# Splitting the three-term matmul products into separately gated passes, and reordering tensor, scalar and GpSimd work with matching PSUM bank turns

A Trainium2 kernel in raw Bass, reviewed for correctness before it was run.

## The reference

~~~python
import numpy as np
import jax
import jax.numpy as jnp
def _softmax(x, axis=-1):
    return jax.nn.softmax(x, axis=axis)
def _gelu(x):
    return jax.nn.gelu(x, approximate=True)
def _silu(x):
    return jax.nn.silu(x)
def _sigmoid(x):
    return jax.nn.sigmoid(x)
def _layernorm(x, axis=-1, eps=1e-05):
    m = jnp.mean(x, axis=axis, keepdims=True)
    v = jnp.var(x, axis=axis, keepdims=True)
    return (x - m) / jnp.sqrt(v + eps)
def _scatter_add(tgt, idx, src, axis=0):
    return tgt.at[idx].add(src)
def _segment_sum(src, seg, n):
    return jax.ops.segment_sum(src, seg, n)
kernel_name = 'mk_seq_preln_d1_jaxref_r4_5ae320'
def setup_inputs(seed: int=0):
    np.random.seed(seed)
    _w = jnp.asarray
    def _L0_attn_setup():
        import jax, jax.numpy as jnp
        import numpy as np
        B, N, DIM, H, DH = (1, 512, 256, 16, 64)
        EPS = 0.001
        def _split_heads(t):
            b, n, _ = t.shape
            return t.reshape(b, n, H, DH).transpose(0, 2, 1, 3)
        key = jax.random.key(seed)
        ks = jax.random.split(key, 6)
        x = jax.random.normal(ks[0], (B, N, DIM), dtype=jnp.float32)
        scale = 1.0 / np.sqrt(DIM)
        Wq = jax.random.normal(ks[1], (DIM, H * DH), dtype=jnp.float32) * scale
        Wk = jax.random.normal(ks[2], (DIM, H * DH), dtype=jnp.float32) * scale
        Wv = jax.random.normal(ks[3], (DIM, H * DH), dtype=jnp.float32) * scale
        Wo = jax.random.normal(ks[4], (H * DH, DIM), dtype=jnp.float32) * (1.0 / np.sqrt(H * DH))
        bo = jax.random.normal(ks[5], (DIM,), dtype=jnp.float32) * 0.01
        return {'x': x, 'Wq': Wq, 'Wk': Wk, 'Wv': Wv, 'Wo': Wo, 'bo': bo}
    _L0_attn_in = _L0_attn_setup()
    def _L0_ffn_setup():
        import jax, jax.numpy as jnp
        import numpy as np
        BLOCK = 16
        _GRID = jnp.array([0.0, 0.5, 1.0, 1.5, 2.0, 3.0, 4.0, 6.0], dtype=jnp.float32)
        _MID = jnp.array([0.25, 0.75, 1.25, 1.75, 2.5, 3.5, 5.0], dtype=jnp.float32)
        def fp4_quant_dequant(x):
            shape = x.shape
            xb = x.reshape(shape[:-1] + (shape[-1] // BLOCK, BLOCK))
            scale = jnp.max(jnp.abs(xb), axis=-1, keepdims=True) / 6.0
            scale = jnp.maximum(scale, jnp.float32(1e-12))
            xn = xb / scale
            idx = jnp.searchsorted(_MID, jnp.abs(xn))
            q = _GRID[idx] * jnp.sign(xn) * scale
            return q.reshape(shape)
        def fp4_linear(x, w):
            xq = fp4_quant_dequant(x)
            wq = fp4_quant_dequant(w)
            return jnp.einsum('bsk,nk->bsn', xq, wq)
        key = jax.random.key(seed)
        k1, k2, k3, k4 = jax.random.split(key, 4)
        H, I = (256, 704)
        x = jax.random.normal(k1, (4, 1024, H), dtype=jnp.float32)
        w_gate = jax.random.normal(k2, (I, H), dtype=jnp.float32) * 0.02
        w_up = jax.random.normal(k3, (I, H), dtype=jnp.float32) * 0.02
        w_down = jax.random.normal(k4, (H, I), dtype=jnp.float32) * 0.02
        return {'x': x, 'w_gate': w_gate, 'w_up': w_up, 'w_down': w_down}
    _L0_ffn_in = _L0_ffn_setup()
    _d = {'L0_attn_x': _L0_attn_in['x'], 'L0_attn_Wq': _L0_attn_in['Wq'], 'L0_attn_Wk': _L0_attn_in['Wk'], 'L0_attn_Wv': _L0_attn_in['Wv'], 'L0_attn_Wo': _L0_attn_in['Wo'], 'L0_attn_bo': _L0_attn_in['bo'], 'L0_ffn_w_gate': _L0_ffn_in['w_gate'], 'L0_ffn_w_up': _L0_ffn_in['w_up'], 'L0_ffn_w_down': _L0_ffn_in['w_down']}
    _x0 = _d['L0_attn_x']
    _d['L0_attn_x'] = jax.random.normal(jax.random.fold_in(jax.random.key(seed), 1), (16, 512, 256), dtype=_x0.dtype)
    del _x0
    return _d
def reference(L0_attn_x, L0_attn_Wq, L0_attn_Wk, L0_attn_Wv, L0_attn_Wo, L0_attn_bo, L0_ffn_w_gate, L0_ffn_w_up, L0_ffn_w_down):
    def _L0_attn_ref(x, Wq, Wk, Wv, Wo, bo):
        import jax, jax.numpy as jnp
        import numpy as np
        B, N, DIM, H, DH = (1, 512, 256, 16, 64)
        EPS = 0.001
        def _split_heads(t):
            b, n, _ = t.shape
            return t.reshape(b, n, H, DH).transpose(0, 2, 1, 3)
        b, n, _ = x.shape
        q = _split_heads(x @ Wq)
        k = _split_heads(x @ Wk)
        v = _split_heads(x @ Wv)
        q = jax.nn.relu(q) + EPS
        k = jax.nn.relu(k) + EPS
        k_cumsum = jnp.cumsum(k, axis=2)
        context = jnp.cumsum(jnp.einsum('bhnd,bhne->bhnde', k, v), axis=2)
        D_inv = 1.0 / jnp.einsum('bhnd,bhnd->bhn', k_cumsum, q)
        attn = jnp.einsum('bhnd,bhnde,bhn->bhne', q, context, D_inv)
        attn = attn.transpose(0, 2, 1, 3).reshape(b, n, H * DH)
        return attn @ Wo + bo
    def _L0_ffn_ref(x, w_gate, w_up, w_down):
        import jax, jax.numpy as jnp
        import numpy as np
        BLOCK = 16
        _GRID = jnp.array([0.0, 0.5, 1.0, 1.5, 2.0, 3.0, 4.0, 6.0], dtype=jnp.float32)
        _MID = jnp.array([0.25, 0.75, 1.25, 1.75, 2.5, 3.5, 5.0], dtype=jnp.float32)
        def fp4_quant_dequant(x):
            shape = x.shape
            xb = x.reshape(shape[:-1] + (shape[-1] // BLOCK, BLOCK))
            scale = jnp.max(jnp.abs(xb), axis=-1, keepdims=True) / 6.0
            scale = jnp.maximum(scale, jnp.float32(1e-12))
            xn = xb / scale
            idx = jnp.searchsorted(_MID, jnp.abs(xn))
            q = _GRID[idx] * jnp.sign(xn) * scale
            return q.reshape(shape)
        def fp4_linear(x, w):
            xq = fp4_quant_dequant(x)
            wq = fp4_quant_dequant(w)
            return jnp.einsum('bsk,nk->bsn', xq, wq)
        gate = fp4_linear(x, w_gate)
        y = fp4_linear(x, w_up)
        h = jax.nn.silu(gate) * y
        return fp4_linear(h, w_down)
    x = L0_attn_x
    x = x + _L0_attn_ref(_layernorm(x, axis=-1), L0_attn_Wq, L0_attn_Wk, L0_attn_Wv, L0_attn_Wo, L0_attn_bo)
    x = x + _L0_ffn_ref(_layernorm(x, axis=-1), L0_ffn_w_gate, L0_ffn_w_up, L0_ffn_w_down)
    return x
_drawn_inputs = setup_inputs
def setup_inputs(seed=0):
    import zlib
    import numpy as np
    out = dict(_drawn_inputs(seed))
    spreads = {}
    factors = {'L0_attn_bo': 5.269}
    for name, (base, spread) in spreads.items():
        noise = np.random.default_rng([zlib.crc32(name.encode()), seed]).standard_normal(out[name].shape)
        drawn = base * np.exp(spread * noise) if base else spread * noise
        out[name] = jnp.asarray(drawn.astype(out[name].dtype))
    for name, factor in factors.items():
        out[name] = (out[name] * factor).astype(out[name].dtype)
    return out
~~~

## The kernel before

This version passed the check below.

Parts that the change does not touch are left out, as marked.

~~~python
from contextlib import ExitStack
import concourse.bass as bass
from concourse import mybir
ALU = mybir.AluOpType
ACT = mybir.ActivationFunctionType
AX = mybir.AxisListType
F32 = mybir.dt.float32
F32R = mybir.dt.float32r
I32 = mybir.dt.int32
BF16 = mybir.dt.bfloat16
P = 128
HALF = 2
FP4_BLOCK = 16
QK_EPS = 0.001
LN_EPS = 1e-5
EXPONENT_BITS = 0x7F800000
MAGIC = 1.5 * 2.0 ** 22
HALFWAY_DOWN = 1.0 + 2.0 ** -22
SCALE_FLOOR = 1e-12
SQUARE_SCALE = 2.0 ** 11 / 6.0 ** 0.5
SQUARE_SHIFT = 341.0 * 2.0 ** 14
TIE_DOWN = 1.0 - 2.0 ** -22
class Banks:
    def __init__(self, table):
        self.table = table
        self.last = {}
    def take(self, pe, key, seq, sem, value):
        k = self.table[key]
        if k in self.last:
            was, count, at = self.last[k]
            pe.wait_ge(was, count(at))
        self.last[k] = (sem, value, seq)
        return k
def in_turn(keys, banks):
    return {key: n % banks for n, key in enumerate(keys)}
def build_program(nc, x, Wq, Wk, Wv, Wo, bo, w_gate, w_up, w_down, out):
    SEQS, N, DIM = x.shape
    INNER = Wq.shape[1]
    FFN = w_gate.shape[0]
    DH = 64
    HEADS = INNER // DH
    PAIRS = HEADS // 2
    CHUNKS = N // P
    UNITS = CHUNKS // HALF
    ALL_CHUNKS = SEQS * CHUNKS
    ALL_HALVES = SEQS * UNITS
    KD = DIM // P
    KI = INNER // P
    KF = -(-FFN // P)
    FPAD = KF * P
    FH = FFN // 2
    VW = DH + 1
    XB, HB = DIM // FP4_BLOCK, FFN // FP4_BLOCK
    HALF_PAIRS = PAIRS // 2
    HALF_COLS = HALF_PAIRS * VW
    HQ_GROUPS = [(0, 4), (4, KF)]
# ... lines 57 to 59 left out
    with ExitStack() as ctx:
        def sb(name, shape, dt=F32):
            return ctx.enter_context(nc.sbuf_tensor(name, shape, dt))
        def sem(name):
            return ctx.enter_context(nc.semaphore(name))
# ... lines 65 to 112 left out
        banks_all = ctx.enter_context(nc.psum_tensor("bank", [P, 8, 512], F32))
# ... lines 114 to 154 left out
        def side_by_side(name, c, n):
            k = bank_of[name, c, n]
            assert bank_of[name, c, n + 1] == k + 1
            return banks_all[:, k:k + 2, 0:HALF_COLS]
        def exists(n, count):
            return 0 <= n < count
        def run_steps(step):
            for seq in range(SEQS):
                for c in range(CHUNKS):
                    step(seq, c)
            for c in range(2):
                step(SEQS, c)
        keys = []
        for c in range(CHUNKS):
            odd, update = c % 2 == 1, c < CHUNKS - 1
            keys += [("x", c, 0)] * (not odd) + [("scores", c, n) for n in range(4)]
            keys += [("k", c, n) for n in range(2) if update]
            keys += [("v", c, n) for n in range(2)] + [("av", c, n) for n in range(4)]
            keys += [("kv", c, n) for n in range(2) if update] + [("xq", c, 0)]
            for n in range(2):
                keys += [("qk", c, 2 * n), ("qk", c, 2 * n + 1)] * odd + [("hq", c, n)]
            for n in range(2):
                keys += [("gate_up", c, 2 * n), ("gate_up", c, 2 * n + 1), ("attn", c, n)]
            keys += [("qk", c, n) for n in range(4, PAIRS) if odd] + [("down", c, 0), ("wo", c, 0)]
        QK_ORDER = [0, 4, 1, 5, 2, 6, 3, 7]
        first = [("x", "first", 0)] + [("v", "first", n) for n in range(2 * HALF)]
        first += [("qk", "first", n) for n in range(PAIRS)]
        first += [("w", "first", n) for n in range(2 * KD + KF)]
        spread = []
        for key in keys:
            if key[0] in ("av", "kv") and key[2] % 2 == 0 and len(spread) % 8 == 7:
                spread.append(("none", len(spread), 0))
            spread.append(key)
        spread += [("none", len(spread) + k, 0) for k in range(-len(spread) % 8)]
        bank_of = {**in_turn(first, 8), **in_turn(spread, 8)}
        def probs_slot(head):
            return (head // 8 * 2 + head % 2) * 4 + head % 8 // 2
        ffn_jobs = [(which, j, 2 * DIM) for which in ("gate", "up") for j in range(KF // 2)]
        GATE_UP_JOBS = len(ffn_jobs)
        ffn_jobs += [("down", r, FFN) for r in range(KD)]
        JOBS_AT = {"before": (0, 1), (0, "attend"): (2, 3), (0, "end"): (4, 5), (1, "attend"): (6,),
# ... lines 196 to 230 left out
        def _(sp):
# ... lines 232 to 242 left out
            def load_attn_weight(n):
                sp.dma_start(attn_weights[n][0], rows[n]).then_inc(attn_w_loaded[n], 16)
            def load_ffn_weight(n):
                which, j, _ = ffn_jobs[n]
# ... lines 247 to 257 left out
                else:
                    sp.wait_ge(cleared, 1)
                    rest = FFN - (2 * j + 1) * P
                    sp.dma_start(pair[:, 0, :], w[2 * j * P:(2 * j + 1) * P, :]).then_inc(loaded, 16)
                    sp.dma_start(pair[0:rest, 1, :], w[(2 * j + 1) * P:FFN, :]).then_inc(loaded, 16)
            for n in range(3):
                load_attn_weight(n)
# ... lines 265 to 272 left out
            def step(b, c):
                g, u = CHUNKS * b + c, UNITS * b + c // 2
                if c % 2 == 1 and exists(u + 2, ALL_HALVES):
                    load_x(u + 2, c // 2)
                if exists(g - 2, ALL_CHUNKS):
                    sp.wait_ge(out_ready, g - 1)
                    sp.dma_start(out_chunks[g - 2], out_sb[:, c % 2, :]).then_inc(out_stored[c % 2], 16)
            run_steps(step)
            for k in range(2):
                sp.wait_ge(out_stored[k], 16 * ALL_CHUNKS // 2)
        @block.tensor
        def _(pe):
            banks = Banks(bank_of)
            def product3(dst, lhs, rhs, k_tiles, lhs_at, rhs_at):
                last = None
                for kt in range(k_tiles):
                    for n, (i, j) in enumerate(((0, 0), (0, 1), (1, 0))):
                        last = pe.matmul(dst, lhs_at(lhs[i], kt), rhs_at(rhs[j], kt),
                                         start=(kt == 0 and n == 0), stop=(kt == k_tiles - 1 and n == 2))
                return last
            def turn_x(b, c, u):
                pe.wait_ge(xn_ready, u + 1)
                k = banks.take(pe, ("x", c, 0), b, xT_ready, lambda b: (UNITS * b + c // 2 + 2) if c != "first" else 1)
                for kt in range(KD):
                    for t in range(HALF):
                        last = pe.transpose(turn[k][:, kt * HALF + t, :], xn[:, t, kt * P:(kt + 1) * P], ident[:])
                last.then_inc(xT_turned, 1)
            def project_v(b, c, u, t, first=0):
                pe.wait_ge(xT_ready, u + 1)
                for n in range(2):
                    k = banks.take(pe, ("v", c, first + n), b, v_ready,
                                   lambda b, n=n: 4 * (UNITS * b + c // 2 + 1) + 2 * t + n + 1 if c != "first"
                                   else 2 * t + n + 1)
                    product3(bank[k][:], (xT_hi, xT_lo), (wv_hi, wv_lo), KD,
                             lambda w, kt: w[:, kt, t * P:(t + 1) * P],
                             lambda w, kt: w[:, kt, n * 512:(n + 1) * 512]).then_inc(v_projected, 1)
            def project_qk(b, c, u, n0, n1):
                pe.wait_ge(xT_ready, u + 1)
                for n in range(n0, n1):
                    k = banks.take(pe, ("qk", c, n), b, qk_relu,
                                   lambda b, n=n: PAIRS * (UNITS * b + c // 2 + 1) + n + 1 if c != "first" else n + 1)
                    for s in range(2):
                        at = (2 * QK_ORDER[n] + s) * P
                        last = product3(bank[k][:, s * HALF * P:(s + 1) * HALF * P], (wqk_hi, wqk_lo),
                                        (xT_hi, xT_lo), KD, lambda w, kt: w[:, kt, at:at + P],
                                        lambda w, kt: w[:, kt, :])
                    last.then_inc(qk_projected, 1)
            def scores(b, c, g, u):
                t = c % 2
                for n in range(HEADS // 8):
                    pe.wait_ge(qk_ready, PAIRS * u + 4 * (n + 1))
                    to = [banks.take(pe, ("scores", c, 2 * n + odd), b, probs_ready,
                                        lambda b, m=2 * n + odd: 4 * (CHUNKS * b + c) + m + 1) for odd in range(2)]
                    for k in range(4):
                        for odd in range(2):
                            rows = slice(DH * odd, DH * odd + DH)
                            pair = 4 * n + k
                            last = pe.matmul(bank[to[odd]][:, k * P:(k + 1) * P],
                                             qkT[rows, PAIRS + pair, t * P:(t + 1) * P],
                                             qkT[rows, pair, t * P:(t + 1) * P], start=True, stop=True)
                    last.then_inc(scores_done, 2)
            def turn_k(b, c):
                t = c % 2
                for n in range(2):
                    k = banks.take(pe, ("k", c, n), b, k_ready, lambda b, n=n: 2 * ((CHUNKS - 1) * b + c) + n + 1)
                    for j in range(4):
                        last = pe.transpose(turn[k][:, j, :], qkT[:, PAIRS + 4 * n + j, t * P:(t + 1) * P], ident[:])
                    last.then_inc(k_turned, 1)
            def attend(b, c, g, u):
                pe.wait_ge(v_ready, 4 * (u + 1))
                if c:
                    pe.wait_ge(state_ready, (CHUNKS - 1) * b + c)
                v = v1[c // 2]
                to = [[banks.take(pe, ("av", c, 2 * half + odd), b, attn_ready,
                                  lambda b, half=half: 2 * (CHUNKS * b + c) + half + 1) for odd in range(2)]
                      for half in range(2)]
                for half in range(2):
                    pe.wait_ge(probs_ready, 4 * g + 2 * half + 2)
                    for j in range(HALF_PAIRS):
                        for odd in range(2):
                            head = 2 * (HALF_PAIRS * half + j) + odd
                            for th in range(2):
                                last = pe.matmul(bank[to[half][odd]][th * DH:th * DH + DH, j * VW:(j + 1) * VW],
                                                 probs[:, probs_slot(head), th * DH:th * DH + DH],
                                                 v[:, c % 2, head, :],
                                                 start=j == 0, stop=c == 0, skip_group_check=True)
                    if c == 0:
                        last.then_inc(av_done, 1)
                if c:
                    for half in range(2):
                        for j in range(HALF_PAIRS):
                            pair = HALF_PAIRS * half + j
                            for odd in range(2):
                                rows = slice(DH * odd, DH * odd + DH)
                                for th in range(2):
                                    at = c % 2 * P + th * DH
                                    last = pe.matmul(bank[to[half][odd]][th * DH:th * DH + DH, j * VW:(j + 1) * VW],
                                                     qkT[rows, pair, at:at + DH], state[rows, pair, :],
                                                     start=False, stop=True, skip_group_check=True)
                        last.then_inc(av_done, 1)
            def update_state(b, c):
                pe.wait_ge(k_ready, 2 * ((CHUNKS - 1) * b + c + 1))
                v = v1[c // 2]
                for n in range(2):
                    k = banks.take(pe, ("kv", c, n), b, state_ready, lambda b: (CHUNKS - 1) * b + c + 1)
                    for j in range(HALF_PAIRS):
                        pair = HALF_PAIRS * n + j
                        for odd in range(2):
                            last = pe.matmul(bank[k][DH * odd:DH * odd + DH, j * VW:(j + 1) * VW],
                                             k_tok[:, pair * P + DH * odd:pair * P + DH * odd + DH],
                                             v[:, c % 2, 2 * pair + odd, :],
                                             start=j == 0, stop=True, skip_group_check=True)
                last.then_inc(kv_done, 1)
            def turn_attn(b, c, g, n):
                pe.wait_ge(attn_ready, 2 * (g + 1))
                k = banks.take(pe, ("attn", c, n), b, attnT_ready, lambda b: 2 * (CHUNKS * b + c) + n + 1)
                for j in range(4):
                    last = pe.transpose(turn[k][:, j, :], attn[:, (4 * n + j) * P:(4 * n + j + 1) * P], ident[:])
                last.then_inc(attn_turned, 1)
            def project_out(b, c, g):
                pe.wait_ge(attnT_ready, 2 * (g + 1))
                k = banks.take(pe, ("wo", c, 0), b, x2_ready, lambda b: CHUNKS * b + c + 1)
                product3(bank[k][:, 0:DIM], (attnT_hi, attnT_lo), (wo_hi, wo_lo), KI,
                         lambda w, kt: w[:, kt, :], lambda w, kt: w[:, kt, :]).then_inc(wo_done, 1)
            def turn_xq(b, c, g):
                pe.wait_ge(xq_ready, g + 1)
                k = banks.take(pe, ("xq", c, 0), b, xqT_ready, lambda b: CHUNKS * b + c)
                for kt in range(KD):
                    last = pe.transpose(turn[k][:, kt, :], xq[:, kt * P:(kt + 1) * P], ident[:])
                last.then_inc(xq_turned, 1)
            def gate_up(b, c, g, half):
                pe.wait_ge(xqT_ready, g + 1)
                for s, (w, done, used) in enumerate((((wg_hi, wg_lo), gate_done, silu_ready),
                                                     ((wu_hi, wu_lo), up_done, hid_ready))):
                    k = banks.take(pe, ("gate_up", c, 2 * half + s), b, used,
                                   lambda b: 2 * (CHUNKS * b + c - 1) + half + 1)
                    product3(bank[k][:, 0:FH], (xqT_hi, xqT_lo), w, KD, lambda a, kt: a[:, kt, :],
                             lambda a, kt: a[:, kt, half * FH:(half + 1) * FH]).then_inc(done, 1)
            def turn_hq(b, c, g, n):
                pe.wait_ge(hq_ready, g + 1)
                k = banks.take(pe, ("hq", c, n), b, hqT_ready, lambda b: 2 * (CHUNKS * b + c - 2) + n + 1)
                k0, k1 = HQ_GROUPS[n]
                for kt in range(k0, k1):
                    last = pe.transpose(turn[k][:, kt - k0, :], hq[:, kt * P:(kt + 1) * P], ident[:])
                last.then_inc(hq_turned, 1)
            def down(b, c, g):
                pe.wait_ge(hqT_ready, 2 * (g + 1))
                k = banks.take(pe, ("down", c, 0), b, out_ready, lambda b: CHUNKS * b + c - 1)
                product3(bank[k][:, 0:DIM], (hqT_hi, hqT_lo), (wd_hi, wd_lo), KF,
                         lambda w, kt: w[:, kt, :], lambda w, kt: w[:, kt, :]).then_inc(down_done, 1)
            pe.wait_ge(constants_ready, 3)
            turn_x(0, "first", 0)
            pe.wait_ge(attn_w_ready, 1)
            for t in range(HALF):
                project_v(0, "first", 0, t, 2 * t)
            pe.wait_ge(attn_w_ready, 3)
            project_qk(0, "first", 0, 0, PAIRS)
            def turn_weights(jobs):
                for job in jobs:
                    pe.wait_ge(ffn_w_quantized, job + 1)
                    for m, (blocks, *_) in enumerate(ffn_turns(ffn_jobs[job])):
                        m += first_turn_of(job)
                        k = banks.take(pe, ("w", "first", m), 0, ffn_w_ready, lambda b, m=m: m + 1)
                        for col, place in blocks:
                            last = pe.transpose(turn[k][:, place, :], hq[:, col:col + P], ident[:])
                        last.then_inc(ffn_w_turned, 1)
            pe.wait_ge(wo_w_ready, 2)
            turn_weights(JOBS_AT["before"])
            def step(b, c):
                g, u = CHUNKS * b + c, UNITS * b + c // 2
                now, before, before2 = (exists(g - n, ALL_CHUNKS) for n in range(3))
                following = exists(u + 1, ALL_HALVES)
                if c % 2 == 0 and following:
                    turn_x(b, c, u + 1)
                if now:
                    scores(b, c, g, u)
                    if c < CHUNKS - 1:
                        turn_k(b, c)
                    if following:
                        project_v(b, c, u + 1, c % 2)
                    attend(b, c, g, u)
                turn_weights(jobs_at(g, "attend"))
                project = c % 2 == 1 and now and following
                if now and c < CHUNKS - 1:
                    update_state(b, c)
                if before:
                    turn_xq(b, c, g - 1)
                turn_weights(jobs_at(g, "update"))
                if g in (1, 2):
                    pe.wait_ge(ffn_w_ready, first_turn_of(GATE_UP_JOBS if g == 1 else len(ffn_jobs)))
                for n in range(2):
                    if project:
                        project_qk(b, c, u + 1, 2 * n, 2 * n + 2)
                    if before2:
                        turn_hq(b, c, g - 2, n)
                for n in range(2):
                    if before:
                        gate_up(b, c, g - 1, n)
                    if now:
                        turn_attn(b, c, g, n)
                if project:
                    project_qk(b, c, u + 1, 4, PAIRS)
                if before2:
                    down(b, c, g - 2)
                if now:
                    project_out(b, c, g)
                turn_weights(jobs_at(g, "end"))
            run_steps(step)
        @block.scalar
        def _(act):
            def flat(t):
                return t.rearrange("p j t -> p (j t)")
            def evacuate_v(c, u, t, par, first=0):
                for n in range(2):
                    act.wait_ge(v_projected, 4 * u + 2 * t + n + 1)
                    act.activation(v1[par][:, t, n * 8:n * 8 + 8, 0:DH],
                                   bank[bank_of["v", c, first + n]][:].rearrange("p (h e) -> p h e", e=DH),
                                   ACT.Copy).then_inc(v_ready, 1)
            def relu_qk(c, u, n):
                m = QK_ORDER[n]
                act.wait_ge(qk_projected, PAIRS * u + n + 1)
                act.activation(flat(qkT[:, 2 * m:2 * m + 2, :]), bank[bank_of["qk", c, n]][:], ACT.Relu
                               ).then_inc(qk_relu, 1)
            def high_x(c, u):
                act.wait_ge(xT_turned, u + 1)
                act.activation(flat(xT_hi[:]), flat(turn[bank_of["x", c, 0]][:]), ACT.Copy).then_inc(xT_hi_ready, 1)
            def high_weight(n):
                src, hi, _ = attn_weights[n]
                act.wait_ge(attn_w_loaded[n], 16)
                act.activation(hi, src, ACT.Copy).then_inc(attn_w_hi, 1)
            def high_ffn_weights(jobs):
                for job in jobs:
# ... lines 505 to 526 left out
            def step(b, c):
# ... lines 528 to 530 left out
                def high_attn(n):
                    act.wait_ge(attn_turned, 2 * g + n + 1)
                    act.activation(flat(attnT_hi[:, 4 * n:4 * n + 4, :]), flat(turn[bank_of["attn", c, n]][:]),
                                   ACT.Copy).then_inc(attnT_hi_ready, 1)
                def high_hq(n):
                    k0, k1 = HQ_GROUPS[n]
                    act.wait_ge(hq_turned, 2 * (g - 2) + n + 1)
                    act.activation(flat(hqT_hi[:, k0:k1, :]), flat(turn[bank_of["hq", c, n]][:, 0:k1 - k0, :]),
                                   ACT.Copy).then_inc(hqT_hi_ready, 1)
                if c % 2 == 0 and following:
                    high_x(c, u + 1)
                if before:
                    act.wait_ge(ln2_shift, g)
                    act.activation(xn2[:], x2[:, (c - 1) % CHUNKS, :], ACT.Identity, bias=shift2[:],
                                   scale=rstd2[:]).then_inc(xn2_ready, 1)
                if now and c < CHUNKS - 1:
                    for n in range(2):
                        act.wait_ge(k_turned, 2 * ((CHUNKS - 1) * b + c) + n + 1)
                        act.activation(k_tok[:, n * 512:(n + 1) * 512], flat(turn[bank_of["k", c, n]][:]),
                                       ACT.Copy).then_inc(k_ready, 1)
                if before:
                    act.wait_ge(x_scaled_ready, g)
                    act.activation(x_square[:], x_scaled[:], ACT.Square, scale=SQUARE_SCALE
                                   ).then_inc(x_square_ready, 1)
                if now and following:
                    evacuate_v(c, u + 1, c % 2, 1 - c // 2)
                high_ffn_weights(jobs_at(g, "attend"))
                if before:
                    act.wait_ge(xq_turned, g)
                    act.activation(flat(xqT_hi[:]), flat(turn[bank_of["xq", c, 0]][:, 0:KD, :]),
                                   ACT.Copy).then_inc(xqT_hi_ready, 1)
                high_ffn_weights(jobs_at(g, "update"))
                project = c % 2 == 1 and now and following
                for n in range(2):
                    if project:
                        relu_qk(c, u + 1, 2 * n)
                        relu_qk(c, u + 1, 2 * n + 1)
                    if before2:
                        high_hq(n)
                for half in range(2):
                    if before:
                        act.wait_ge(gate_done, 2 * (g - 1) + half + 1)
                        if before2:
                            act.wait_ge(hid_ready, 2 * (g - 2) + half + 1)
                        act.activation(silu[:, half, :], bank[bank_of["gate_up", c, 2 * half]][:, 0:FH],
                                       ACT.Silu).then_inc(silu_ready, 1)
                    if now:
                        high_attn(half)
                if project:
                    for n in range(4, PAIRS):
                        relu_qk(c, u + 1, n)
                if before:
                    act.wait_ge(h_scaled_ready, g)
                    act.activation(h_square[:], h_scaled[:], ACT.Square, scale=SQUARE_SCALE
# ... lines 585 to 590 left out
        def _(pool):
# ... lines 592 to 600 left out
            def rstd_1(u):
# ... lines 602 to 604 left out
                pool.tensor_tensor(shift1[:], minus_mean1[:], rstd1[:], ALU.mult).then_inc(ln1_shift, 1)
            def add_bias(u, par):
                pool.wait_ge(x_loaded[par], 16 * (u // 2 + 1))
                if u >= 2:
                    pool.wait_ge(x2_ready, 2 * u - 2)
                pool.tensor_tensor(x_bias[par][:], x_in[par][:],
                                   bias_row[:].rearrange("p (a d) -> p a d", a=1).broadcast_to([P, HALF, DIM]),
# ... lines 612 to 620 left out
            def round_weights(jobs):
                for job in jobs:
# ... lines 623 to 632 left out
                    pool.tensor_tensor(blocks(hq[:, 0:cols], nb), blocks(scaled, nb),
                                       each(w_scales[job % 2][:, 0:nb], nb), ALU.mult).then_inc(ffn_w_quantized, 1)
            def add_eps(u, n):
                at = qkT[:, 2 * QK_ORDER[n]:2 * QK_ORDER[n] + 2, :].rearrange("p j t -> p (j t)")
                pool.wait_ge(qk_relu, PAIRS * u + n + 1)
                pool.tensor_scalar(at, at, QK_EPS, 1.0, ALU.add, ALU.mult).then_inc(qk_ready, 1)
            rstd_1(0)
            pool.wait_ge(bias_loaded, 16)
            add_bias(0, 0)
            for n in range(3, 5):
                src, hi, lo = attn_weights[n]
                pool.wait_ge(attn_w_hi, n + 1)
                pool.tensor_tensor(lo, src, hi.bitcast(F32), ALU.subtract).then_inc(wo_w_ready, 1)
            rstd_1(1)
            for n in range(PAIRS):
                add_eps(0, n)
            round_weights(JOBS_AT["before"])
            def step(b, c):
                g, u = CHUNKS * b + c, UNITS * b + c // 2
                if c % 2 == 0 and exists(u + 1, ALL_HALVES):
                    add_bias(u + 1, 1 - c // 2)
                if exists(g - 1, ALL_CHUNKS):
                    pool.wait_ge(ln2_var, g)
                    pool.tensor_tensor(rstd2[:], var2[:], minus_half[:, 0:1], ALU.pow).then_inc(ln2_rstd, 1)
                    pool.wait_ge(ln2_rstd, g)
                    pool.tensor_tensor(shift2[:], minus_mean2[:], rstd2[:], ALU.mult).then_inc(ln2_shift, 1)
                for place in ("attend", "update", "end"):
                    round_weights(jobs_at(g, place))
                if exists(g - 1, ALL_CHUNKS):
                    pool.wait_ge(x_grid_ready, g)
                    pool.tensor_tensor(blocks(xq[:], XB), blocks(x_scaled[:], XB), each(x_scale[:], XB),
                                       ALU.mult).then_inc(xq_ready, 1)
                project = c % 2 == 1 and exists(g, ALL_CHUNKS) and exists(u + 1, ALL_HALVES)
                if c % 2 == 1 and exists(g - 2, ALL_CHUNKS):
                    scale_h(g - 2)
                if project:
                    for n in range(4):
                        add_eps(u + 1, n)
                if c % 2 == 1 and exists(u + 2, ALL_HALVES) and exists(g, ALL_CHUNKS):
                    rstd_1(u + 2)
                if c % 2 == 1 and exists(g - 1, ALL_CHUNKS):
                    scale_h(g - 1)
                if project:
                    for n in range(4, PAIRS):
                        add_eps(u + 1, n)
            run_steps(step)
        @block.vector
        def _(dve):
            def flat(t):
                return t.rearrange("p j t -> p (j t)")
            def blocks(t):
                return t.rearrange("p (n k) -> p n k", k=FP4_BLOCK)
            def each(t, n, width):
                return t.rearrange("p (n a) -> p n a", a=1).broadcast_to([P, n, width])
            def low(dst, src, hi, sem, value, done):
                dve.wait_ge(sem, value)
                dve.tensor_tensor(dst, src, hi.bitcast(F32), ALU.subtract).then_inc(done, 1)
            def ln1_begin(u, par):
                dve.wait_ge(x_loaded[par], 16 * (u // 2 + 1))
# ... lines 692 to 696 left out
            def ln1_var_of(u):
# ... lines 698 to 701 left out
                dve.tensor_scalar(minus_mean1[:], mv1[:, :, 0], -1.0, None, ALU.mult)
                dve.tensor_scalar(var1[:], mv1[:, :, 1], LN_EPS, None, ALU.add).then_inc(ln1_var, 1)
            def low_x(c, u):
                low(flat(xT_lo[:]), flat(turn[bank_of["x", c, 0]][:]), flat(xT_hi[:]), xT_hi_ready, u + 1, xT_ready)
# ... lines 706 to 713 left out
            def round_scale(scaled, src, inv, n, inv_ready, scaled_ready, g):
                dve.wait_ge(inv_ready, g + 1)
                dve.scalar_tensor_tensor(blocks(scaled), blocks(src), -TIE_DOWN, each(inv, n, FP4_BLOCK), ALU.mult,
                                         ALU.mult).then_inc(scaled_ready, 1)
            def round_end(scaled, square, square_ready, chain, done, g):
                dve.wait_ge(square_ready, g + 1)
                dve.scalar_tensor_tensor(scaled, square, SQUARE_SHIFT, scaled, ALU.add, ALU.add).then_inc(chain, 1)
                dve.wait_ge(chain, g + 1)
                dve.scalar_tensor_tensor(scaled, square, SQUARE_SHIFT, scaled, ALU.add, ALU.subtract
                                         ).then_inc(done, 1)
            def round_magic(scaled, magic, chain, at):
                dve.tensor_scalar(magic.bitcast(I32), scaled.bitcast(I32), EXPONENT_BITS, None, ALU.bitwise_and
                                  ).then_inc(chain, 1)
                dve.wait_ge(chain, at + 1)
                dve.tensor_scalar(magic, magic, 1.0, MAGIC, ALU.max, ALU.mult).then_inc(chain, 1)
            dve.memset(hq[:, FFN:FPAD], 0.0)
# ... lines 730 to 740 left out
            def quantize(job):
# ... lines 742 to 750 left out
                dve.tensor_reduce(amax, blocks(tile), AX.X, ALU.max, apply_absolute_value=True
                                  ).then_inc(ffn_w_step, 1)
                dve.wait_ge(ffn_w_step, at + 1)
                if job >= 2:
                    dve.wait_ge(ffn_w_quantized, job - 1)
                dve.tensor_scalar(scale, amax, 1 / 6, SCALE_FLOOR, ALU.mult, ALU.max)
                dve.tensor_scalar(inv, amax, HALFWAY_DOWN / 6, SCALE_FLOOR, ALU.mult, ALU.max
                                  ).then_inc(ffn_w_step, 1)
                dve.wait_ge(ffn_w_step, at + 2)
                dve.reciprocal(inv, inv).then_inc(ffn_w_step, 1)
                dve.wait_ge(ffn_w_step, at + 3)
                dve.tensor_tensor(blocks(tile), blocks(tile), each(inv, nb, FP4_BLOCK), ALU.mult
                                  ).then_inc(ffn_w_step, 1)
                dve.wait_ge(ffn_w_step, at + 4)
                if job:
                    dve.wait_ge(ffn_w_round, 2 * job)
# ... lines 767 to 781 left out
            def step(b, c):
# ... lines 783 to 811 left out
                def normalize(half):
                    got = side_by_side("av", c, 2 * half).rearrange("p o (j e) -> p o j e", e=VW)
                    inv = inv_den[:, 8 * half:8 * half + 8].rearrange("p (o j a) -> p o j a", o=2, a=1)
                    to = attn[:, half * 512:(half + 1) * 512].rearrange("p (j o e) -> p o j e", o=2, e=DH)
                    dve.wait_ge(av_done, 2 * g + half + 1)
                    dve.reciprocal(inv, got[:, :, :, DH:VW]).then_inc(den_ready, 1)
                    dve.wait_ge(den_ready, 2 * g + half + 1)
                    dve.tensor_tensor(to, got[:, :, :, 0:DH], inv.broadcast_to([P, 2, HALF_PAIRS, DH]),
# ... lines 820 to 829 left out
                if before:
                    dve.bn_aggr(mv2[:], stats2[:]).then_inc(ln2_mean, 1)
                    dve.wait_ge(ln2_mean, g)
                    dve.tensor_scalar(minus_mean2[:], mv2[:, 0:1], -1.0, None, ALU.mult)
                    dve.tensor_scalar(var2[:], mv2[:, 1:2], LN_EPS, None, ALU.add).then_inc(ln2_var, 1)
                if now:
                    for n in range(1, 4):
# ... lines 837 to 867 left out
                for half in range(2):
                    if before:
                        dve.wait_ge(up_done, 2 * (g - 1) + half + 1)
                        dve.wait_ge(silu_ready, 2 * (g - 1) + half + 1)
                        dve.tensor_tensor(hid[:, half * FH:(half + 1) * FH], silu[:, half, :],
                                          bank[bank_of["gate_up", c, 2 * half + 1]][:, 0:FH],
                                          ALU.mult).then_inc(hid_ready, 1)
                    if now:
                        low_attn(half)
# ... lines 877 to 889 left out
                if before2:
                    dve.wait_ge(down_done, g - 1)
                    if g >= 4:
                        dve.wait_ge(out_stored[c % 2], 16 * (2 * b + c // 2 - 1))
                    dve.tensor_tensor(out_sb[:, c % 2, :], bank[bank_of["down", c, 0]][:, 0:DIM],
                                      x2[:, (c - 2) % CHUNKS, :], ALU.add).then_inc(out_ready, 1)
                if now:
                    dve.wait_ge(wo_done, g + 1)
                    dve.wait_ge(x_bias_ready, u + 1)
                    dve.tensor_tensor(x2[:, c, :], bank[bank_of["wo", c, 0]][:, 0:DIM], x_bias[par][:, c % 2, :],
                                      ALU.add).then_inc(x2_ready, 1)
                    dve.wait_ge(x2_ready, g + 1)
                    dve.bn_stats(stats2[:], x2[:, c, :]).then_inc(ln2_stats, 1)
                low_ffn_weights(jobs_at(g, "end"))
            run_steps(step)
_INS = ["L0_attn_x", "L0_attn_Wq", "L0_attn_Wk", "L0_attn_Wv", "L0_attn_Wo", "L0_attn_bo",
        "L0_ffn_w_gate", "L0_ffn_w_up", "L0_ffn_w_down"]
def kernel(**inputs):
# ... lines 908 to 913 left out
    for name in _INS:
        a = _np.ascontiguousarray(inputs[name])
        arrays[f"in_{name}"] = a
        args.append(nc.dram_tensor(f"in_{name}", a.shape, _mybir.dt.from_np(a.dtype), kind="ExternalInput").ap())
    args.append(nc.dram_tensor("out", inputs["L0_attn_x"].shape, _mybir.dt.float32, kind="ExternalOutput").ap())
# ... lines 919 to 922 left out
~~~

## The change

The kernel computes each fp32 product with a weight as hi·hi + hi·lo + lo·hi. Except in `project_qk`, which still waits for the low part at its start, the change runs the two passes that need only the high activation part as soon as that part is ready, and waits for the low part only before the third pass. In attention, the running-state product goes before the probability product. In odd chunks the transpose of the quantized x moves behind the first two q/k projections, and GpSimd takes `add_bias` later and the last `add_eps` calls earlier, so that engines wait less on one another.

~~~diff
--- before.py
+++ after.py
@@ -169,11 +169,12 @@
             odd, update = c % 2 == 1, c < CHUNKS - 1
             keys += [("x", c, 0)] * (not odd) + [("scores", c, n) for n in range(4)]
             keys += [("k", c, n) for n in range(2) if update]
             keys += [("v", c, n) for n in range(2)] + [("av", c, n) for n in range(4)]
-            keys += [("kv", c, n) for n in range(2) if update] + [("xq", c, 0)]
+            keys += [("kv", c, n) for n in range(2) if update] + [("xq", c, 0)] * (not odd)
             for n in range(2):
-                keys += [("qk", c, 2 * n), ("qk", c, 2 * n + 1)] * odd + [("hq", c, n)]
+                keys += [("qk", c, 2 * n), ("qk", c, 2 * n + 1)] * odd + [("xq", c, 0)] * (odd and n == 0)
+                keys += [("hq", c, n)]
             for n in range(2):
                 keys += [("gate_up", c, 2 * n), ("gate_up", c, 2 * n + 1), ("attn", c, n)]
             keys += [("qk", c, n) for n in range(4, PAIRS) if odd] + [("down", c, 0), ("wo", c, 0)]
         QK_ORDER = [0, 4, 1, 5, 2, 6, 3, 7]
@@ -282,41 +283,48 @@
                 sp.wait_ge(out_stored[k], 16 * ALL_CHUNKS // 2)
         @block.tensor
         def _(pe):
             banks = Banks(bank_of)
-            def product3(dst, lhs, rhs, k_tiles, lhs_at, rhs_at):
-                last = None
+            def product(dst, lhs_at, rhs_at, k_tiles, first=False, last=False):
                 for kt in range(k_tiles):
-                    for n, (i, j) in enumerate(((0, 0), (0, 1), (1, 0))):
-                        last = pe.matmul(dst, lhs_at(lhs[i], kt), rhs_at(rhs[j], kt),
-                                         start=(kt == 0 and n == 0), stop=(kt == k_tiles - 1 and n == 2))
-                return last
+                    at = pe.matmul(dst, lhs_at(kt), rhs_at(kt), start=first and kt == 0,
+                                   stop=last and kt == k_tiles - 1)
+                return at
             def turn_x(b, c, u):
                 pe.wait_ge(xn_ready, u + 1)
                 k = banks.take(pe, ("x", c, 0), b, xT_ready, lambda b: (UNITS * b + c // 2 + 2) if c != "first" else 1)
                 for kt in range(KD):
                     for t in range(HALF):
                         last = pe.transpose(turn[k][:, kt * HALF + t, :], xn[:, t, kt * P:(kt + 1) * P], ident[:])
                 last.then_inc(xT_turned, 1)
             def project_v(b, c, u, t, first=0):
-                pe.wait_ge(xT_ready, u + 1)
+                at = slice(t * P, (t + 1) * P)
+                pe.wait_ge(xT_hi_ready, u + 1)
                 for n in range(2):
+                    cols = slice(n * 512, (n + 1) * 512)
                     k = banks.take(pe, ("v", c, first + n), b, v_ready,
                                    lambda b, n=n: 4 * (UNITS * b + c // 2 + 1) + 2 * t + n + 1 if c != "first"
                                    else 2 * t + n + 1)
-                    product3(bank[k][:], (xT_hi, xT_lo), (wv_hi, wv_lo), KD,
-                             lambda w, kt: w[:, kt, t * P:(t + 1) * P],
-                             lambda w, kt: w[:, kt, n * 512:(n + 1) * 512]).then_inc(v_projected, 1)
+                    dst = bank[k][:]
+                    product(dst, lambda kt: xT_hi[:, kt, at], lambda kt: wv_hi[:, kt, cols], KD, first=True)
+                    if c == "first" and not t:
+                        pe.wait_ge(attn_w_ready, 1)
+                    product(dst, lambda kt: xT_hi[:, kt, at], lambda kt: wv_lo[:, kt, cols], KD)
+                    if not n:
+                        pe.wait_ge(xT_ready, u + 1)
+                    product(dst, lambda kt: xT_lo[:, kt, at], lambda kt: wv_hi[:, kt, cols], KD, last=True
+                            ).then_inc(v_projected, 1)
             def project_qk(b, c, u, n0, n1):
                 pe.wait_ge(xT_ready, u + 1)
                 for n in range(n0, n1):
                     k = banks.take(pe, ("qk", c, n), b, qk_relu,
                                    lambda b, n=n: PAIRS * (UNITS * b + c // 2 + 1) + n + 1 if c != "first" else n + 1)
                     for s in range(2):
-                        at = (2 * QK_ORDER[n] + s) * P
-                        last = product3(bank[k][:, s * HALF * P:(s + 1) * HALF * P], (wqk_hi, wqk_lo),
-                                        (xT_hi, xT_lo), KD, lambda w, kt: w[:, kt, at:at + P],
-                                        lambda w, kt: w[:, kt, :])
+                        at = slice((2 * QK_ORDER[n] + s) * P, (2 * QK_ORDER[n] + s + 1) * P)
+                        dst = bank[k][:, s * HALF * P:(s + 1) * HALF * P]
+                        product(dst, lambda kt: wqk_hi[:, kt, at], lambda kt: xT_hi[:, kt, :], KD, first=True)
+                        product(dst, lambda kt: wqk_lo[:, kt, at], lambda kt: xT_hi[:, kt, :], KD)
+                        last = product(dst, lambda kt: wqk_hi[:, kt, at], lambda kt: xT_lo[:, kt, :], KD, last=True)
                     last.then_inc(qk_projected, 1)
             def scores(b, c, g, u):
                 t = c % 2
                 for n in range(HEADS // 8):
@@ -345,8 +353,19 @@
                 v = v1[c // 2]
                 to = [[banks.take(pe, ("av", c, 2 * half + odd), b, attn_ready,
                                   lambda b, half=half: 2 * (CHUNKS * b + c) + half + 1) for odd in range(2)]
                       for half in range(2)]
+                if c:
+                    for half in range(2):
+                        for j in range(HALF_PAIRS):
+                            pair = HALF_PAIRS * half + j
+                            for odd in range(2):
+                                rows = slice(DH * odd, DH * odd + DH)
+                                for th in range(2):
+                                    at = c % 2 * P + th * DH
+                                    pe.matmul(bank[to[half][odd]][th * DH:th * DH + DH, j * VW:(j + 1) * VW],
+                                              qkT[rows, pair, at:at + DH], state[rows, pair, :],
+                                              start=j == 0, stop=False, skip_group_check=True)
                 for half in range(2):
                     pe.wait_ge(probs_ready, 4 * g + 2 * half + 2)
                     for j in range(HALF_PAIRS):
                         for odd in range(2):
@@ -354,23 +373,10 @@
                             for th in range(2):
                                 last = pe.matmul(bank[to[half][odd]][th * DH:th * DH + DH, j * VW:(j + 1) * VW],
                                                  probs[:, probs_slot(head), th * DH:th * DH + DH],
                                                  v[:, c % 2, head, :],
-                                                 start=j == 0, stop=c == 0, skip_group_check=True)
-                    if c == 0:
-                        last.then_inc(av_done, 1)
-                if c:
-                    for half in range(2):
-                        for j in range(HALF_PAIRS):
-                            pair = HALF_PAIRS * half + j
-                            for odd in range(2):
-                                rows = slice(DH * odd, DH * odd + DH)
-                                for th in range(2):
-                                    at = c % 2 * P + th * DH
-                                    last = pe.matmul(bank[to[half][odd]][th * DH:th * DH + DH, j * VW:(j + 1) * VW],
-                                                     qkT[rows, pair, at:at + DH], state[rows, pair, :],
-                                                     start=False, stop=True, skip_group_check=True)
-                        last.then_inc(av_done, 1)
+                                                 start=not c and j == 0, stop=True, skip_group_check=True)
+                    last.then_inc(av_done, 1)
             def update_state(b, c):
                 pe.wait_ge(k_ready, 2 * ((CHUNKS - 1) * b + c + 1))
                 v = v1[c // 2]
                 for n in range(2):
@@ -389,41 +395,54 @@
                 for j in range(4):
                     last = pe.transpose(turn[k][:, j, :], attn[:, (4 * n + j) * P:(4 * n + j + 1) * P], ident[:])
                 last.then_inc(attn_turned, 1)
             def project_out(b, c, g):
+                k = banks.take(pe, ("wo", c, 0), b, x2_ready, lambda b: CHUNKS * b + c + 1)
+                dst = bank[k][:, 0:DIM]
+                pe.wait_ge(attnT_hi_ready, 2 * (g + 1))
+                product(dst, lambda kt: attnT_hi[:, kt, :], lambda kt: wo_hi[:, kt, :], KI, first=True)
+                product(dst, lambda kt: attnT_hi[:, kt, :], lambda kt: wo_lo[:, kt, :], KI)
                 pe.wait_ge(attnT_ready, 2 * (g + 1))
-                k = banks.take(pe, ("wo", c, 0), b, x2_ready, lambda b: CHUNKS * b + c + 1)
-                product3(bank[k][:, 0:DIM], (attnT_hi, attnT_lo), (wo_hi, wo_lo), KI,
-                         lambda w, kt: w[:, kt, :], lambda w, kt: w[:, kt, :]).then_inc(wo_done, 1)
+                product(dst, lambda kt: attnT_lo[:, kt, :], lambda kt: wo_hi[:, kt, :], KI, last=True
+                        ).then_inc(wo_done, 1)
             def turn_xq(b, c, g):
                 pe.wait_ge(xq_ready, g + 1)
                 k = banks.take(pe, ("xq", c, 0), b, xqT_ready, lambda b: CHUNKS * b + c)
                 for kt in range(KD):
                     last = pe.transpose(turn[k][:, kt, :], xq[:, kt * P:(kt + 1) * P], ident[:])
                 last.then_inc(xq_turned, 1)
             def gate_up(b, c, g, half):
-                pe.wait_ge(xqT_ready, g + 1)
-                for s, (w, done, used) in enumerate((((wg_hi, wg_lo), gate_done, silu_ready),
-                                                     ((wu_hi, wu_lo), up_done, hid_ready))):
+                cols = slice(half * FH, (half + 1) * FH)
+                pe.wait_ge(xqT_hi_ready, g + 1)
+                for s, (w_hi, w_lo, done, used) in enumerate(((wg_hi, wg_lo, gate_done, silu_ready),
+                                                              (wu_hi, wu_lo, up_done, hid_ready))):
                     k = banks.take(pe, ("gate_up", c, 2 * half + s), b, used,
                                    lambda b: 2 * (CHUNKS * b + c - 1) + half + 1)
-                    product3(bank[k][:, 0:FH], (xqT_hi, xqT_lo), w, KD, lambda a, kt: a[:, kt, :],
-                             lambda a, kt: a[:, kt, half * FH:(half + 1) * FH]).then_inc(done, 1)
+                    dst = bank[k][:, 0:FH]
+                    product(dst, lambda kt: xqT_hi[:, kt, :], lambda kt: w_hi[:, kt, cols], KD, first=True)
+                    product(dst, lambda kt: xqT_hi[:, kt, :], lambda kt: w_lo[:, kt, cols], KD)
+                    pe.wait_ge(xqT_ready, g + 1)
+                    product(dst, lambda kt: xqT_lo[:, kt, :], lambda kt: w_hi[:, kt, cols], KD, last=True
+                            ).then_inc(done, 1)
             def turn_hq(b, c, g, n):
                 pe.wait_ge(hq_ready, g + 1)
                 k = banks.take(pe, ("hq", c, n), b, hqT_ready, lambda b: 2 * (CHUNKS * b + c - 2) + n + 1)
                 k0, k1 = HQ_GROUPS[n]
                 for kt in range(k0, k1):
                     last = pe.transpose(turn[k][:, kt - k0, :], hq[:, kt * P:(kt + 1) * P], ident[:])
                 last.then_inc(hq_turned, 1)
             def down(b, c, g):
+                k = banks.take(pe, ("down", c, 0), b, out_ready, lambda b: CHUNKS * b + c - 1)
+                dst = bank[k][:, 0:DIM]
+                pe.wait_ge(hqT_hi_ready, 2 * (g + 1))
+                product(dst, lambda kt: hqT_hi[:, kt, :], lambda kt: wd_hi[:, kt, :], KF, first=True)
+                product(dst, lambda kt: hqT_hi[:, kt, :], lambda kt: wd_lo[:, kt, :], KF)
                 pe.wait_ge(hqT_ready, 2 * (g + 1))
-                k = banks.take(pe, ("down", c, 0), b, out_ready, lambda b: CHUNKS * b + c - 1)
-                product3(bank[k][:, 0:DIM], (hqT_hi, hqT_lo), (wd_hi, wd_lo), KF,
-                         lambda w, kt: w[:, kt, :], lambda w, kt: w[:, kt, :]).then_inc(down_done, 1)
+                product(dst, lambda kt: hqT_lo[:, kt, :], lambda kt: wd_hi[:, kt, :], KF, last=True
+                        ).then_inc(down_done, 1)
             pe.wait_ge(constants_ready, 3)
             turn_x(0, "first", 0)
-            pe.wait_ge(attn_w_ready, 1)
+            pe.wait_ge(attn_w_hi, 1)
             for t in range(HALF):
                 project_v(0, "first", 0, t, 2 * t)
             pe.wait_ge(attn_w_ready, 3)
             project_qk(0, "first", 0, 0, PAIRS)
@@ -454,16 +473,18 @@
                 turn_weights(jobs_at(g, "attend"))
                 project = c % 2 == 1 and now and following
                 if now and c < CHUNKS - 1:
                     update_state(b, c)
-                if before:
+                if before and not project:
                     turn_xq(b, c, g - 1)
                 turn_weights(jobs_at(g, "update"))
                 if g in (1, 2):
                     pe.wait_ge(ffn_w_ready, first_turn_of(GATE_UP_JOBS if g == 1 else len(ffn_jobs)))
                 for n in range(2):
                     if project:
                         project_qk(b, c, u + 1, 2 * n, 2 * n + 2)
+                    if project and before and n == 0:
+                        turn_xq(b, c, g - 1)
                     if before2:
                         turn_hq(b, c, g - 2, n)
                 for n in range(2):
                     if before:
@@ -554,18 +575,22 @@
                                    ).then_inc(x_square_ready, 1)
                 if now and following:
                     evacuate_v(c, u + 1, c % 2, 1 - c // 2)
                 high_ffn_weights(jobs_at(g, "attend"))
-                if before:
+                def high_xq():
                     act.wait_ge(xq_turned, g)
                     act.activation(flat(xqT_hi[:]), flat(turn[bank_of["xq", c, 0]][:, 0:KD, :]),
                                    ACT.Copy).then_inc(xqT_hi_ready, 1)
+                project = c % 2 == 1 and now and following
+                if before and not project:
+                    high_xq()
                 high_ffn_weights(jobs_at(g, "update"))
-                project = c % 2 == 1 and now and following
                 for n in range(2):
                     if project:
                         relu_qk(c, u + 1, 2 * n)
                         relu_qk(c, u + 1, 2 * n + 1)
+                    if project and before and n == 0:
+                        high_xq()
                     if before2:
                         high_hq(n)
                 for half in range(2):
                     if before:
@@ -648,10 +673,8 @@
                 add_eps(0, n)
             round_weights(JOBS_AT["before"])
             def step(b, c):
                 g, u = CHUNKS * b + c, UNITS * b + c // 2
-                if c % 2 == 0 and exists(u + 1, ALL_HALVES):
-                    add_bias(u + 1, 1 - c // 2)
                 if exists(g - 1, ALL_CHUNKS):
                     pool.wait_ge(ln2_var, g)
                     pool.tensor_tensor(rstd2[:], var2[:], minus_half[:, 0:1], ALU.pow).then_inc(ln2_rstd, 1)
                     pool.wait_ge(ln2_rstd, g)
@@ -661,21 +684,26 @@
                 if exists(g - 1, ALL_CHUNKS):
                     pool.wait_ge(x_grid_ready, g)
                     pool.tensor_tensor(blocks(xq[:], XB), blocks(x_scaled[:], XB), each(x_scale[:], XB),
                                        ALU.mult).then_inc(xq_ready, 1)
+                if c % 2 == 0 and exists(u + 1, ALL_HALVES):
+                    add_bias(u + 1, 1 - c // 2)
                 project = c % 2 == 1 and exists(g, ALL_CHUNKS) and exists(u + 1, ALL_HALVES)
                 if c % 2 == 1 and exists(g - 2, ALL_CHUNKS):
                     scale_h(g - 2)
                 if project:
                     for n in range(4):
                         add_eps(u + 1, n)
+                if project:
+                    for n in range(4, 6):
+                        add_eps(u + 1, n)
                 if c % 2 == 1 and exists(u + 2, ALL_HALVES) and exists(g, ALL_CHUNKS):
                     rstd_1(u + 2)
+                if project:
+                    for n in range(6, PAIRS):
+                        add_eps(u + 1, n)
                 if c % 2 == 1 and exists(g - 1, ALL_CHUNKS):
                     scale_h(g - 1)
-                if project:
-                    for n in range(4, PAIRS):
-                        add_eps(u + 1, n)
             run_steps(step)
         @block.vector
         def _(dve):
             def flat(t):
~~~

## The check

The check is the build for the chip, then a run in the instruction-level simulator with its race detector on. The run must end, and the outputs must be finite and agree with the reference within bounds. The ways it can end:

A. it passes
B. a data race: two accesses to the same memory (SBUF, PSUM or DRAM) that nothing orders, a PSUM bank conflict among them
C. a semaphore race: a wait that different increments can meet, or an increment or clear that is not ordered with a wait and can change what the wait sees
D. deadlock or hang: instructions wait on each other for ever, whether the build finds the cycle, the simulator stops, or the run times out
E. NaN or inf turns up in an output or on the way
F. wrong values: finite, but they differ from the reference by more than the check allows
G. a read of memory that was never written or still holds another tile's data, or an access out of bounds
H. the build refuses the kernel: no space, an operand or instruction that the hardware rules do not allow, or a check of the builder such as low-precision accumulation
I. the chip stops the program with an error

## The review, before the run

**Product passes.** Each rewritten caller keeps the same three terms and slices. `start` is set only on the first pass at `kt == 0`, and `stop` only on the third. In `project_qk` the two column halves share a bank, but the first half finishes before the second half's `start`. By the Trainium skill's PSUM page, that flag clears written-bits and not data. Safe.

**New waits.** `xT_hi_ready` and `xqT_hi_ready` rise once per unit and once per chunk. `attnT_hi_ready` and `hqT_hi_ready` rise twice per chunk, and PE waits for `2 * (g + 1)`. Each shown increment comes from ACT alone, in order. The low-part waits remain before the third pass. In the prologue `attn_w_hi >= 1` covers `wv_hi`, and `attn_w_ready >= 1` precedes `wv_lo`.

**Overwrites of the high parts.** `high_x`, `high_xq`, `high_attn` and `high_hq` each wait for a PE transpose issued after every PE read of the old contents. Safe.

**Early start against PSUM readers.** In chunk 0, `x` is bank 0, `v0` is bank 7 and `v1` is bank 0 again. `take` makes `v1` wait for `xT_ready`, so DVE has finished `low_x`. `take` follows real issue order, so skipped keys and the non-project order do no harm.

**Attend.** State matmuls set `start` at `j == 0` for each bank and 64-partition half; later `j` overwrite cleared columns. For `c > 0` the probability matmuls use `start=False` and accumulate. For `c == 0` they start the group. `av_done` still rises twice per chunk, after the last write of that half. `state_ready`, `v_ready` and the `qk_ready` waits in `scores` all precede it.

**Bank table.** The number of keys before each `av` and `kv` pair is unchanged. The pairs start at slots 9, 11, 13, 34, 36, 38, 68, 70, 72, 91 and 93; none is 7 mod 8, so adjacency holds.

**New bank waits in chunk 1.** Slots are now `qk0` 40, `qk1` 41, `xq` 42. The first two wait on `v_ready`. `xq` now shares a bank with `av0`, so `turn_xq` needs `attn_ready`, and DVE must normalize before its low part of xq. The old version already suggests this at g = 1: `w6` and `w7` take the banks of `av1` and `av2`, and GpSimd rounds that step's weights before it writes `xq`.

**GpSimd order.** `add_eps` 4 to 7 now precede `scale_h(g - 1)`. ACT runs those relus before `h_square`, which the h grid needs, so this order follows the data. The banks of `qk4` to `qk7` wait on `qk_relu`, `hqT_ready` (at g = 1 `ffn_w_ready`, if job 7 sits there), `silu_ready` and `hid_ready`, none of which needs the later `scale_h`. `rstd_1(u + 2)` feeds xn for a later unit. `add_bias(u + 1)` keeps its `x_loaded` and `x2_ready` waits, and its result is needed only in the next unit.

**Drain steps.** PE and ACT define `project` identically. The last odd chunk and the two extra steps fall back to the old xq order on both engines.

**Least trust: g = 1.** `turn_weights(jobs_at(g, "update"))` now precedes `turn_xq` on PE, and ACT matches. If job 7 sits there, its turns use banks 5 and 6. Bank 6 was `kv0`, so PE waits for `state_ready` before `turn_xq`. A cycle needs DVE to do its low part of xq before the state update. Those lines are left out; PE issues `update_state` before `turn_xq` in both versions, and the natural DVE order matches. `qk2` and `qk3` wait for `ffn_w_ready` 8 and 9, but come after `turn_xq`.

**Numerics.** Only fp32 summation order changes. A rare flip at an FP4 rounding edge was already possible.

A 0.84, B 0.03, C 0.01, D 0.08, E 0.005, F 0.02, G 0.005, H 0.005, I 0.005.
Forecast: A.

## The result

The version passed the check. It also gave the right result on a Trainium2 chip.

## Why

The check passed and the chip gave the right result, so no wait of this program stayed unmet. The slips named below are not run.

**Attention order.** For `c > 0` the state matmuls come first with `start=j == 0`. The probability matmuls follow with `start=not c and j == 0`, which is false there, so they add. There is one start per bank and 64-partition half. By the Trainium skill's PSUM page it clears the written-bits of the whole bank on those quadrants, and the later `j` columns overwrite. Had the probability line kept `start=j == 0`, the bits set by the state matmuls would have been cleared and the state term overwritten: finite, wrong values.

`av_done` for half 0 can now rise before half 1 reads its probabilities when `c > 0`. Chunk 0 already worked that way. The halves use different banks: slots 34, 35 and 36, 37 in chunk 1 are banks 2, 3 and 4, 5. The state reads moved earlier, but `pe.wait_ge(state_ready, (CHUNKS - 1) * b + c)` still stands before them.

**Early first passes.** `project_v` starts at `xT_hi_ready` while DVE may still read the turned x. In chunk 0 that x is in bank 0, `v0` is in bank 7 and `v1` is in bank 0. `banks.take` makes `v1` wait for `xT_ready >= 2b + 2`, a wait that PE has already met before the third pass of `v0`. In chunk 2, x and `v1` share bank 3 with the same wait form.

`gate_up` also reuses the bank of the turned xq. In chunk 1, xq and the third gate_up key share bank 2; in chunk 3 they share bank 1. `take` waits for `xqT_ready`, which PE has by then already met before the third pass of the first key. The third pass of each product still follows the wait for the low part. Leaving that wait out would let PE read low bytes that DVE has not yet written.

**Waits with two increments per chunk.** `project_out` and `down` wait for `2 * (g + 1)` on the high-part semaphores. A count of `2 * g + 1` would admit the read of the second group too early.

**The moved xq.** In chunk 1 the slots are `qk0` 40, `qk1` 41, `xq` 42. Before the change they were `xq` 40, `qk0` 41, `qk1` 42. Bank 2 was last used by `av0`, so the wait for `attn_ready` moved from `qk1` to `xq`. On PE, `attend` comes first, then `turn_xq`. On DVE, the normalization of half 0 must come before the low part of xq, or the two engines would wait for each other.

The DVE call order is in left-out lines, but the earlier program bears on it. At g = 1, PE's `turn_weights(jobs_at(g, "attend"))` stood before `turn_xq`. If job 6 makes turns 6 and 7, as the counts suggest, they use banks 3 and 4. Those need `attn_ready` for both halves. That version passed, so DVE normalized first there. The present pass settles that order for chunk 1 of every sequence.

In chunk 3, `xq` is slot 97, bank 1, after `v0`. Except in the last sequence, where `v0` is skipped, it waits for `v_ready`, which ACT raises before its xq copy.

**Bank adjacency.** The key count per chunk and the number of keys before each `av` and `kv` pair are unchanged. The filler rule and `assert bank_of[name, c, n + 1] == k + 1` guard the rest.

**GpSimd order.** ACT runs relus 4 to 7 before `h_square`, so placing all `add_eps` before `scale_h(g - 1)` follows the data. `add_bias` keeps its waits on `x_loaded` and `x2_ready`.

The runs do not settle whether the reordering saves time, which single waits are indispensable, or the exact order of the left-out DVE lines beyond its being free of a cycle.

## On a chip

The chip gave the right result, but a chip run samples few timings. The Trainium skill's PSUM page says that colliding reads near the edge of the overlap can return wrong data even without the error being raised. The guards against that here are the bank waits in `Banks.take`, which hold back PE's writes, and the waits of the reading engines on PE and on each other. They hold whatever the engines' speeds.

## The review in hindsight

The forecast was right. The deciding step was to lay out the bank slots, find that "`xq` now shares a bank with `av0`", and see that this adds a wait for `attn_ready` before `turn_xq`. That was a new dependency that could have closed a cycle.

The support given for it was roundabout. The review argued that "GpSimd rounds that step's weights before it writes `xq`". The direct evidence is PE's own order: `turn_weights(jobs_at(g, "attend"))` precedes `turn_xq` in both versions, and its turns at g = 1 need the banks of `av1` and `av2` free. It also did not point out that the old `qk1` carried this wait.

Two places went unworked. Chunk 3 gives xq a different bank partner, `v0`. `gate_up` reuses the xq bank for its third key in the odd chunks. `take` orders the bank reuse in both.

## What to carry to other kernels

When operations move within a rotating bank table, recompute the slots of every chunk shape and list which wait each operation inherits whose slot, or whose bank's previous user, changed. Then check that the engine meeting that wait reaches it before it needs that operation's result. When accumulation terms are reordered, move `start` with the first term: a second start in the same bank and quadrant while the sum is still open clears its written-bits, so that matmuls which should add overwrite the partial sum, with no error on the chip.
